# A change to a kernel

A Trainium2 kernel in raw Bass for eight cores. Each change is traced through the code before it is run; then its result is given, and at the end why.

## The inputs

From the reference program:

~~~python
kernel_name = 'mk_adaln_d1_jaxref_1024_7c2897'
def setup_inputs(seed: int = 0):
    np.random.seed(seed)
    _w = jnp.asarray
    def _L0_attn_setup():
        import jax, jax.numpy as jnp
        import numpy as np
        B, L, D = (4, 4096, 1024)
        NEG_BIG = -1e+30
        def log_g(x):
            return jnp.where(x >= 0.0, jnp.log(jax.nn.relu(x) + 0.5), -jax.nn.softplus(-x))
        key = jax.random.key(seed)
        ks = jax.random.split(key, 4)
        std = np.sqrt(2.0 / D)
        x = jax.random.normal(ks[0], (B, L, D), dtype=jnp.float32)
        W_f = jax.random.normal(ks[1], (D, D), dtype=jnp.float32) * std
        W_i = jax.random.normal(ks[2], (D, D), dtype=jnp.float32) * std
        W_h = jax.random.normal(ks[3], (D, D), dtype=jnp.float32) * std
        b_f = jnp.zeros((D,), dtype=jnp.float32)
        b_i = jnp.zeros((D,), dtype=jnp.float32)
        b_h = jnp.zeros((D,), dtype=jnp.float32)
        return {'x': x, 'W_f': W_f, 'b_f': b_f, 'W_i': W_i, 'b_i': b_i, 'W_h': W_h, 'b_h': b_h}
    _L0_attn_in = _L0_attn_setup()
    def _L0_ffn_setup():
        import jax, jax.numpy as jnp
        import numpy as np
        QB = 127.0
        EPS = 1e-05
        def _ste(x, q):
            return x + jax.lax.stop_gradient(q - x)
        def bitlinear(x, W, b):
            w_scale = jnp.clip(jnp.mean(jnp.abs(W)), EPS, None)
            Wq = _ste(W, jnp.clip(jnp.round(W / w_scale), -1.0, 1.0) * w_scale)
            x_scale = jnp.clip(jnp.max(jnp.abs(x), axis=-1, keepdims=True), EPS, None)
            xq = _ste(x, jnp.clip(jnp.round(x * (QB / x_scale)), -QB - 1.0, QB) * (x_scale / QB))
            return jnp.einsum('bnd,hd->bnh', xq, Wq) + b
        key = jax.random.key(seed)
        k0, k1, k2 = jax.random.split(key, 3)
        B, N, D = (8, 4096, 1024)
        H = int(D * 4.0)
        x = jax.random.normal(k0, (B, N, D), dtype=jnp.float32)
        W1 = jax.random.normal(k1, (H, D), dtype=jnp.float32) * 0.02
        b1 = jnp.zeros((H,), dtype=jnp.float32)
        W2 = jax.random.normal(k2, (D, H), dtype=jnp.float32) * 0.02
        b2 = jnp.zeros((D,), dtype=jnp.float32)
        return {'x': x, 'W1': W1, 'b1': b1, 'W2': W2, 'b2': b2}
    _L0_ffn_in = _L0_ffn_setup()
    _L0_c = _w((lambda *s: np.random.randn(*s).astype(np.float32) * 0.05)(8, 1024))
    _L0_wmod = _w((lambda *s: np.random.randn(*s).astype(np.float32) * 0.05)(1024, 6 * 1024) * (1024 ** -0.5))
    _d = {
        "L0_attn_x": _L0_attn_in["x"],
        "L0_attn_W_f": _L0_attn_in["W_f"],
        "L0_attn_b_f": _L0_attn_in["b_f"],
        "L0_attn_W_i": _L0_attn_in["W_i"],
        "L0_attn_b_i": _L0_attn_in["b_i"],
        "L0_attn_W_h": _L0_attn_in["W_h"],
        "L0_attn_b_h": _L0_attn_in["b_h"],
        "L0_ffn_W1": _L0_ffn_in["W1"],
        "L0_ffn_b1": _L0_ffn_in["b1"],
        "L0_ffn_W2": _L0_ffn_in["W2"],
        "L0_ffn_b2": _L0_ffn_in["b2"],
        "L0_c": _L0_c,
        "L0_wmod": _L0_wmod,
    }
    _x0 = _d["L0_attn_x"]
    _d["L0_attn_x"] = jax.random.normal(jax.random.fold_in(jax.random.key(seed), 1), (8, 2048, 1024), dtype=_x0.dtype)
    del _x0
    return _d
~~~

## The kernel

This version passes the check below. Parts that the changes do not touch are left out, as marked.

~~~python
import numpy as np
import concourse.bass as bass
import concourse.mybir as mybir
from concourse.bass_utils import run_bass_kernel_spmd
F32 = mybir.dt.float32
BF16 = mybir.dt.bfloat16
F16 = mybir.dt.float16
FP8 = mybir.dt.float8e4
U16 = mybir.dt.uint16
AF = mybir.ActivationFunctionType
ALU = mybir.AluOpType
AX = mybir.AxisListType
B, L, D, HID = 8, 2048, 1024, 4096
KC = D // 128
HC = HID // 128
NT = 512
T = L // NT
NP = HC // 2
RING = 12
PRE = 15
# ... lines 21 to 32 left out
def stream_jobs():
    jobs = [("mod", j) for j in range(PRE, 24)]
    n, m = 0, 24
    for half in range(2, 7):
        for c in ABS_PLAN[half]:
            if c == "m":
                jobs.append(("mod", m))
                m += 1
            else:
                jobs.append(("abs", 0, n))
# ... lines 43 to 58 stand in the diff
            s = n % 10
        elif n < t2:
            s = (n - t1) % 5
        else:
            s = (0, 1, 2, 3, 4, 10, 11)[(n - t2) % 7]
# ... lines 64 to 69 left out
def bank_users():
    users = [("st", 0, 0), ("st", 0, 1)]
    for q in range(4 * 2 * T):
        users += [("mix", q, gi) for gi in range(3)]
        t, e = q // 8, q % 8
        if e == (5 if t == 0 else 4) and t < 3:
# ... lines 76 to 89 stand in the diff
    nc = bass.Bass("TRN2", target_bir_lowering=False)
    def din(name, shape, dt=F32):
        return nc.dram_tensor(name, shape, dt, kind="ExternalInput").ap()
    xL = din("xL", [T, 128, KC * NT])
# ... lines 94 to 101 left out
    w2qd = nc.dram_tensor("w2qd", [KC, 128, HC * 128], FP8, kind="Internal").ap()
    def sb(name, shape, dt):
        return nc.alloc_sbuf_tensor(name, shape, dt).ap()
    X = sb("X", [128, T * KC * NT], BF16)
    HS = [sb("HS0", [128, KC * NT], BF16), sb("HS1", [128, KC * NT], BF16)]
    W1Q = sb("W1Q", [128, HC * 1024], FP8)
    RG = [sb("RG%d" % i, [128, 1024], F32) for i in range(5)]
# ... lines 109 to 114 left out
    MB = sb("MB", [128, NT], BF16)
    RB = sb("RB", [128, NT], BF16)
    MSQ = sb("MSQ", [128, NT], F32)
    B127 = sb("B127", [128, NT], BF16)
    BS1a = sb("BS1a", [128, NT], F32)
    SX = sb("SX", [128, 4 * NT], F32)
    LMX = sb("LMX", [128, 2 * NT], BF16)
# ... lines 122 to 126 left out
    GBW = sb("GBW", [128, KC], F32)
# ... lines 128 to 140 left out
    BS1 = [BS1a, SX[:, 0:NT]]
    BS2 = [SX[:, NT:2 * NT], SX[:, 2 * NT:3 * NT]]
    MC = MSQ[:, 0:256].bitcast(BF16)
    DGB = MSQ[:, 256:512].bitcast(BF16)
    SQ = W1Q[:, 24 * 1024:32 * 1024].bitcast(BF16)
    CBC = W1Q[:, 20 * 1024:24 * 1024].bitcast(F32)
    def kib(a, b):
        return R[:, a * 512:b * 512]
    def mw(e):
        return kib(6 * e, 6 * e + 6)
    G = [kib(48, 56).bitcast(F32), kib(56, 64).bitcast(F32)]
    S = [kib(64, 72).bitcast(F32), SX[:]]
    LT = [kib(72, 80).bitcast(F32), kib(80, 88).bitcast(F32)]
    PRM = [W1Q[:, i * 4096:(i + 1) * 4096].bitcast(F32) for i in range(5)]
    PRM += [kib(48 + 4 * i, 52 + 4 * i).bitcast(F32) for i in range(10)]
    H1 = [kib(0, 32), kib(32, 64)]
# ... lines 157 to 168 stand in the diff
    B1V, B2V = CPF[:, 24:56], CPF[:, 56:64]
    for col, val in ((64, EPS_LN), (65, -0.5), (66, -MAGIC), (67, 0.0)):
        nc.const_aps.register(F32, val, CPF[:, col:col + 1])
    def sem(name):
        return nc.alloc_semaphore(name)
    sCN = sem("consts")
    sON = sem("ones")
# ... lines 176 to 183 stand in the diff
    sSil = sem("silu_c")
    sCb = sem("c_copied")
    sMod = sem("mod_done")
# ... lines 187 to 190 left out
    sMn = sem("ln_mean")
    sVr = sem("ln_var")
    sRs = sem("ln_rstd")
# ... lines 194 to 199 left out
    sX2 = sem("x2")
    sAbA = sem("abs_act")
    sAbD = sem("abs_dve")
    sAsum = sem("abs_sum")
    sAmm = sem("abs_mm")
    sWsc = sem("w_scale")
    sTm = sem("tern_round")
    sTq = sem("tern_sign")
# ... lines 208 to 212 left out
    sBv = sem("scale_evac")
    sXq = sem("x_quant")
    sF1 = sem("ffn1_mm")
    sE1 = sem("ffn1_scale")
    sGe = sem("gelu")
    sHq = sem("h_quant")
    sF2 = sem("ffn2_mm")
    sO1 = sem("out_scale")
    sO2 = sem("out_add")
    def xt(t, k=None, n=1):
        o = t * KC * NT
        if k is None:
            return X[:, o:o + KC * NT]
        return X[:, o + k * NT:o + (k + n) * NT]
    def ch(buf, k, n=1):
        return buf[:, k * NT:(k + n) * NT]
    def wide(ap, n):
        return ap.rearrange("p (n c) -> p n c", n=n)
    def rep(ap, n):
        return ap.unsqueeze(1).to_broadcast([128, n, NT])
    def slot(s):
        return MODC[:, s * 8:(s + 1) * 8]
    def ring_slot(n):
        return RG[SLOT[n]]
    def ring_wait(E, n):
        E.wait_ge(sRing[SLOT[n]], 16 * SLOT_N[n])
    def item_abs(m, i):
        return job_index("abs", m, i)
    def item_tern(m, i):
        return job_index("tern", m, i)
    def wait_ring_free(E, n):
# ... lines 244 to 250 stand in the diff
        job = JOBS[p]
        if job[0] == "mod":
            E.wait_ge(sMod, job[1] + 1)
        elif job[0] == "tern":
            E.wait_ge(sTq, 32 * job[1] + job[2] + 1)
# ... lines 256 to 264 left out
    def bank(*user):
        return PS[bank_pos(*user) % 8]
    def wait_bank_free(E, *user):
# ... lines 268 to 273 left out
        elif u[0] == "st" and u[2] == 0:
            E.wait_ge(sMn, u[1] + 1)
        elif u[0] == "st":
            E.wait_ge(sVr, u[1] + 1)
        elif u[0] == "abs":
# ... lines 279 to 284 stand in the diff
            return wmodC[job[1]]
        return (w1T if job[1] == 0 else w2T)[job[2]]
    def sync_program(E):
        def load_item(n):
# ... lines 289 to 327 stand in the diff
        E.dma_start(out=wide(xt(0), KC), in_=wide(xL[0], KC)).then_inc(sX[0], 16)
        E.memset(ONB[:], 1.0)
        E.memset(ONF[:], 1.0).then_inc(sON, 1)
        E.wait_ge(sPr[5], 16)
        E.dma_start(out=mw(0), in_=wmx[0]).then_inc(sMW[0], 16)
        E.wait_ge(sPr[10], 16)
        E.dma_start(out=mw(1), in_=wmx[1]).then_inc(sMW[1], 16)
# ... lines 335 to 337 left out
        E.dma_start(out=wide(xt(1), KC), in_=wide(xL[1], KC)).then_inc(sX[1], 16)
        for e in range(4, KC):
            E.dma_start(out=mw(e), in_=wmx[e]).then_inc(sMW[e], 16)
        ring_wait(E, job_index("mod", 20))
        E.dma_start(out=wide(xt(2), KC), in_=wide(xL[2], KC)).then_inc(sX[2], 16)
        E.wait_ge(sMix, 3 * 10)
        E.dma_start(out=wide(xt(3), KC), in_=wide(xL[3], KC)).then_inc(sX[3], 16)
        def tern_round(m, i):
            n = item_tern(m, i)
            ring_wait(E, n)
            E.wait_ge(sWsc, m + 1)
            E.tensor_scalar(ring_slot(n), ring_slot(n), WSI[:, m:m + 1], MAGIC,
# ... lines 350 to 356 stand in the diff
            for i in range(4):
                tern_round(1, 4 * d + i)
            if d >= 1:
                store_w2q(d - 1)
        store_w2q(KC - 1)
    def tensor_program(E):
        def stats(n, src):
            slot_sq = SQ if n < 5 else HS[(n % 4) % 2]
            b0, b1 = (bank("st", n, 0), bank("st", n, 1)) if n < 5 else (PS[6], PS[7])
            if n < 5:
                wait_bank_free(E, "st", n, 0)
            for k in range(KC):
                E.matmul(b0[:, :], ONB[:], ch(src, k), start=(k == 0), stop=(k == KC - 1))
            if n < 5:
                wait_bank_free(E, "st", n, 1)
            E.wait_ge(sSq, 2 * n + 2)
            for k in range(KC):
                i = E.matmul(b1[:, :], ONB[:], ch(slot_sq, k), start=(k == 0),
                             stop=(k == KC - 1))
            i.then_inc(sSt, 1)
        def abs_sum(m):
            b = bank("abs") if m == 0 else PS[6]
            if m == 0:
                wait_bank_free(E, "abs")
            E.wait_ge(sAsum, m + 1)
            E.matmul(b[:, 0:1], ONF[:], ASUM[:, m:m + 1], start=True,
                     stop=True).then_inc(sAmm, 1)
        def max_transposes(c):
            t = bank("tp") if c == 0 else PS[6]
            if c == 0:
                wait_bank_free(E, "tp")
            E.wait_ge(sMc, c + 1)
            for b in range(4):
                i = E.matmul(t[:, b * 128:(b + 1) * 128], MC[:, b * 128:(b + 1) * 128],
                             IDB[:], start=True, stop=True)
            i.then_inc(sTp, 1)
        def scale_bcast(c):
            b0, b1 = (bank("bc", 0), bank("bc", 1)) if c == 0 else (PS[6], PS[7])
            if c == 0:
                wait_bank_free(E, "bc", 0)
                wait_bank_free(E, "bc", 1)
            E.wait_ge(sDg, c + 1)
            E.matmul(b0[:, :], ONB[:], DGB[:], start=True, stop=True)
            E.matmul(b1[:, :], ONF[:], DGF[c][:], start=True, stop=True).then_inc(sBc, 1)
        def mix_group(q):
# ... lines 402 to 404 left out
            for gi in range(3):
                wait_bank_free(E, "mix", q, gi)
                b = bank("mix", q, gi)
                for k in range(KC):
                    if e == 0 and gi == 0:
                        E.wait_ge(sHh, 8 * t + k + 1)
                    i = E.matmul(b[:, :],
                                 mw(e)[:, gi * 1024 + k * 128:gi * 1024 + (k + 1) * 128],
                                 ch(HS[t % 2], k), start=(k == 0), stop=(k == KC - 1))
                i.then_inc(sMix, 1)
        def ffn1_pair(t, p):
            g = NP * t + p
            bank = 2 * (g % 3)
            if g >= 3:
                E.wait_ge(sE1, g - 2)
# ... lines 420 to 427 stand in the diff
                E.wait_ge(sXq, 2 * (t + 1))
            for c in range(2):
                hc = 2 * p + c
                for k in range(KC):
                    i = E.matmul(PS[bank + c][:, :],
# ... lines 433 to 452 stand in the diff
        E.wait_ge(sX[0], 16)
        stats(0, xt(0))
        for q in range(8 * T):
            t, e = q // 8, q % 8
            mix_group(q)
            if e == (5 if t == 0 else 4) and t < 3:
                stats(t + 1, xt(t + 1))
# ... lines 460 to 469 stand in the diff
            if p == 1:
                E.wait_ge(sBv, 1)
                E.wait_ge(sX2, 16)
                stats(5, xt(1))
            if p == 9:
                E.wait_ge(sMn, 6)
                E.wait_ge(sVr, 6)
                max_transposes(1)
            if p == 12:
                scale_bcast(1)
        for p in range(NP):
            ffn1_pair(1, p)
            if p == 3:
                E.wait_ge(sBv, 2)
# ... lines 484 to 520 stand in the diff
        E.dma_start(out=IDF[:], in_=idn).then_inc(sCN, 16)
        E.wait_ge(sCN, 48)
        E.activation(CBC, CBC, AF.Silu).then_inc(sSil, 1)
        def squares(n, half, src):
            slot_sq = SQ if n < 5 else HS[(n % 4) % 2]
            if 1 <= n < 5:
                E.wait_ge(sSt, n)
            E.activation(ch(slot_sq, 4 * half, 4), src, AF.Square).then_inc(sSq, 1)
        def mean(n):
            E.wait_ge(sSt, n + 1)
            if n >= 1:
                E.wait_ge(sNa, n)
            b = bank("st", n, 0) if n < 5 else PS[6]
            E.activation(MB[:], b[:, :], AF.Identity, scale=1.0 / D)
            E.activation(MSQ[:], b[:, :], AF.Square, scale=1.0 / D).then_inc(sMn, 1)
        def rstd(n):
            E.wait_ge(sVr, n + 1)
            E.activation(MSQ[:], MSQ[:], AF.Ln, bias=EPS_LN).then_inc(sA, ca.up())
            E.wait_ge(sA, ca.n)
            E.activation(RB[:], MSQ[:], AF.Exp, scale=-0.5).then_inc(sRs, 1)
        def evac(q):
            h, e, i = q // 4, q % 8, q % 4
            if i == 0 and h >= 2:
                E.wait_ge(sX2, 4 * (h - 1))
            E.wait_ge(sMix, 3 * q + 1)
            E.activation(ch(S[h % 2], i), bank("mix", q, 0)[:, :], AF.Softplus, scale=-1.0,
                         bias=NBF[:, e:e + 1]).then_inc(sEvA, 1)
            E.wait_ge(sMix, 3 * q + 2)
            E.activation(ch(LT[h % 2], i), bank("mix", q, 1)[:, :], AF.Softplus, scale=-1.0,
                         bias=NBI[:, e:e + 1]).then_inc(sEvA, 1)
            E.wait_ge(sMix, 3 * q + 3)
            E.activation(ch(G[h % 2], i), bank("mix", q, 2)[:, :], AF.Identity,
                         bias=BHP[:, e:e + 1]).then_inc(sEvA, 1)
        def gate_sig(h):
            E.wait_ge(sD, h + 1)
            E.activation(S[h % 2], S[h % 2], AF.Sigmoid, scale=-1.0)
            E.activation(LT[h % 2], G[h % 2], AF.Sigmoid, bias=-0.5).then_inc(sTh, 1)
# ... lines 558 to 562 left out
        def tern_sign(m, i):
            n = item_tern(m, i)
            E.wait_ge(sTm, 32 * m + i + 1)
            if m == 0:
                if i == 20:
                    E.wait_ge(sCb, 1)
# ... lines 569 to 580 stand in the diff
            E.wait_ge(sBc, c + 1)
            b0, b1 = (bank("bc", 0), bank("bc", 1)) if c == 0 else (PS[6], PS[7])
            E.activation(b127, b0[:, :], AF.Identity)
            E.activation(bs[:], b1[:, :], AF.Identity).then_inc(sBv, 1)
        def gelu_pair(t, p):
            g = NP * t + p
# ... lines 587 to 593 stand in the diff
                E.activation(ch(H1[t % 2], hc), ch(ET[g % 2], c), AF.Gelu,
                             bias=B1V[:, hc:hc + 1]).then_inc(sGe, 1)
        E.wait_ge(sX[0], 16)
        squares(0, 0, xt(0, 0, 4))
        squares(0, 1, xt(0, 4, 4))
        mean(0)
        rstd(0)
        n_abs = 0
        n_tern = 0
        for h in range(2 * T):
            t, s = h // 2, h % 2
            for i in range(4):
                evac(4 * h + i)
                if t == 0 and s == 1 and i < 2:
                    if i == 0:
                        E.wait_ge(sX[1], 16)
                    squares(1, i, xt(1, 4 * i, 4))
                if t in (1, 2) and s == 0 and i in (0, 2):
                    if i == 0:
                        E.wait_ge(sX[t + 1], 16)
                    squares(t + 1, i // 2, xt(t + 1, 2 * i, 4))
                if h == 5 and i in (0, 2):
                    if i == 0:
                        E.wait_ge(sX2, 8)
# ... lines 618 to 627 stand in the diff
                    if h == 6:
                        rstd(4)
                    if h >= 1:
                        gate_sig(h - 1)
                    if 2 <= h < 7:
                        for r in range(ABS_PLAN[h].count("a")):
                            while ABS_KIND[n_abs] != "a":
# ... lines 635 to 646 stand in the diff
        E.wait_ge(sX2, 16)
        squares(5, 0, xt(1, 0, 4))
        squares(5, 1, xt(1, 4, 4))
        for p in range(NP):
            gelu_pair(0, p)
            if p < 10:
                tern_sign(0, 12 + 2 * p)
                tern_sign(0, 13 + 2 * p)
# ... lines 655 to 657 left out
            if p == 1:
                mean(5)
            if p == 2:
                rstd(5)
            if p == 11:
                scale_evac(1, BS1[1], B127X)
        for p in range(NP):
            gelu_pair(1, p)
            if p < 10:
                abs_item(1, 12 + 2 * p)
# ... lines 668 to 701 stand in the diff
        def small(i):
            i.then_inc(sV, q_.up())
        def settle():
# ... lines 705 to 710 left out
        def mod_col(j):
            if j < PRE:
                E.wait_ge(sPr[j], 16)
                w = PRM[j]
            else:
                ring_wait(E, job_index("mod", j))
                w = ring_slot(job_index("mod", j))
            c = CBG if j >= 40 else CBC
            E.scalar_tensor_tensor(w[:], w[:], 1.0, c, ALU.mult, ALU.mult,
                                   accum_out=MODC[:, j:j + 1]).then_inc(sMod, 1)
        def var(n):
            E.wait_ge(sMn, n + 1)
            b = bank("st", n, 1) if n < 5 else PS[7]
            E.scalar_tensor_tensor(MSQ[:], b[:, :], 1.0 / D, MSQ[:], ALU.mult,
                                   ALU.subtract).then_inc(sVr, 1)
        def norm_sub(n, half, src):
            buf = HS[(n % 4) % 2]
            E.wait_ge(sRs, n + 1)
            small(E.tensor_tensor(wide(ch(buf, 4 * half, 4), 4), wide(src, 4), rep(MB, 4),
                                  ALU.subtract))
        def norm_mul(n, half, last):
            buf = HS[(n % 4) % 2]
            settle()
            i = E.tensor_tensor(wide(ch(buf, 4 * half, 4), 4), wide(ch(buf, 4 * half, 4), 4),
# ... lines 735 to 739 left out
        def affine(n, k, mul, add, done):
            c = ch(HS[(n % 4) % 2], k)
            E.tensor_scalar(c, c, mul[:, k:k + 1], add[:, k:k + 1], ALU.mult,
                            ALU.add).then_inc(done, 1)
        def sign_floor(dst, src, extra):
            small(E.tensor_scalar(dst[:], src, 0.0, 2.0, ALU.is_ge, ALU.mult))
            small(E.tensor_scalar(TMPa[:], src, -1.0, None, ALU.mult))
            settle()
            small(E.tensor_scalar(dst[:], dst[:], -1.0, extra, ALU.add, ALU.mult))
# ... lines 749 to 761 left out
        def gate_scan(h):
# ... lines 763 to 768 left out
            if t < 3:
                settle()
                small(E.tensor_copy(KL[:, e:e + 4], wide(G[h % 2], 4)[:, :, NT - 1]))
        def gate_x2(h):
# ... lines 773 to 776 left out
            for i in range(4):
                x = xt(t, e + i)
                E.scalar_tensor_tensor(x, ch(G[h % 2], i), GAN[:, e + i:e + i + 1], x, ALU.mult,
                                       ALU.add).then_inc(sX2, 1)
# ... lines 781 to 785 left out
        def abs_total(m):
            if m == 0:
                wait_abs(E, m, ABS_KIND.rindex("d"))
                wait_abs(E, m, ABS_KIND.rindex("a"))
            else:
                wait_abs(E, m, 31)
            E.tensor_reduce(ASUM[:, m:m + 1], ABS[m][:], AX.X, ALU.add).then_inc(sAsum, 1)
        def w_scale(m):
            E.wait_ge(sAmm, m + 1)
            b = bank("abs") if m == 0 else PS[6]
            small(E.tensor_scalar(WSV[:, m:m + 1], b[:, 0:1], 1.0 / (HID * D), EPS_Q,
                                  ALU.mult, ALU.max))
            settle()
            E.reciprocal(WSI[:, m:m + 1], WSV[:, m:m + 1]).then_inc(sWsc, 1)
        mc_ = Count()
        def combine(c, mx):
            settle()
            if c >= 1:
                E.wait_ge(sTp, c)
                E.wait_ge(sBc, c)
            E.tensor_tensor(MC, mx[:, 0:NT], mx[:, NT:2 * NT], ALU.max).then_inc(sMc, mc_.up())
        def scales(c, m):
# ... lines 808 to 810 left out
            b = bank("tp") if c == 0 else PS[6]
# ... lines 812 to 826 left out
            E.tensor_tensor(wide(DGF[c], 4), IDF[:].unsqueeze(1).to_broadcast([128, 4, 128]),
# ... lines 828 to 835 left out
        def h2_norm(n, half):
            t = n - 4
            norm_sub(n, half, xt(t, 4 * half, 4))
            norm_mul(n, half, half == 1)
            if half == 0:
                settle()
            else:
                E.wait_ge(sNa, n + 1)
            for k in range(4 * half, 4 * half + 4):
                affine(n, k, CB1, slot(3), sH2)
        def magnitude(dst, src):
            small(E.tensor_scalar(dst.bitcast(U16), src.bitcast(U16), 0x7FFF, None,
                                  ALU.bitwise_and))
        def h2_max(n):
            buf = HS[(n % 4) % 2]
            tmp = SQ[:, 0:2 * NT] if n == 4 else AB
            E.wait_ge(sH2, 8 * (n - 3))
            E.wait_ge(sMc, mc_.n)
            settle()
            magnitude(LMX[:], ch(buf, 0, 2))
            for k in (2, 4, 6):
                settle()
                magnitude(tmp, ch(buf, k, 2))
                settle()
                small(E.tensor_tensor(LMX[:], LMX[:], tmp, ALU.max))
        def x_quant(t, c):
            E.wait_ge(sBv, c + 1)
            quant(HS[t % 2], 0, B127X, sXq)
            quant(HS[t % 2], 4, B127X, sXq)
        def ffn1_evac(t, p):
            g = NP * t + p
# ... lines 867 to 872 stand in the diff
            E.wait_ge(sGe, 2 * (NP * t + p + 1))
            settle()
            if p == 0:
                E.wait_ge(sMc, mc_.n)
            magnitude(MX if p == 0 else AB, ch(H1[t % 2], 2 * p, 2))
        def h_max(t, p):
            if p >= 1:
                settle()
                small(E.tensor_tensor(MX, MX, AB, ALU.max))
        def ffn1_step(t, p):
            if p >= 2:
                h_mag(t, p - 2)
            ffn1_evac(t, p)
            if p >= 2:
                h_max(t, p - 2)
        def ffn1_rest(t):
            for p in (NP - 2, NP - 1):
                h_mag(t, p)
                h_max(t, p)
        def h_quant(t, c, k):
# ... lines 893 to 905 stand in the diff
                                   ALU.add).then_inc(sO2, 1)
        def plan(h, lo, hi):
            d = sum(ABS_PLAN[k].count("a") + ABS_PLAN[k].count("d") for k in range(2, h))
            m = 24 + sum(ABS_PLAN[k].count("m") for k in range(2, h))
            for n, c in enumerate(ABS_PLAN[h]):
                if c == "m":
                    if lo <= n < hi:
                        mod_col(m)
# ... lines 914 to 918 left out
        def ln1_norm(n):
            for half in range(2):
                norm_sub(n, half, xt(n, 4 * half, 4))
                norm_mul(n, half, half == 1)
                if half == 0:
                    settle()
                else:
                    E.wait_ge(sNa, n + 1)
                for k in range(4 * half, 4 * half + 4):
                    affine(n, k, CA1, slot(0), sHh)
        E.wait_ge(sSil, 1)
        for j in range(6):
            mod_col(j)
        var(0)
        for j in range(6, 9):
            mod_col(j)
        for half in range(2):
            norm_sub(0, half, xt(0, 4 * half, 4))
            norm_mul(0, half, half == 1)
        for j in range(9, 16):
            mod_col(j)
# ... lines 940 to 944 left out
            affine(0, k, CA1, slot(0), sHh)
        for h in range(1, 2 * T):
# ... lines 947 to 956 stand in the diff
                sign_floor(GAN, slot(2), -1.0)
                E.tensor_tensor(GAN[:], GAN[:], TMPa[:], ALU.mult).then_inc(sGa, 1)
                gate_x2(0)
            elif h < 6:
                if s == 1:
                    var(t + 1)
                    plan(h, 0, 1)
                    ln1_norm(t + 1)
# ... lines 965 to 978 left out
            elif h == 6:
                var(4)
                plan(6, 0, 2)
                h2_norm(4, 0)
                h2_norm(4, 1)
                gate_v(5)
# ... lines 985 to 1000 stand in the diff
            ffn1_step(0, p)
            if p == 2:
                var(5)
            if p == 3:
                h2_norm(5, 0)
            if p == 4:
                h2_norm(5, 1)
            if p == 5:
                h2_max(5)
                combine(1, LMX)
# ... lines 1011 to 1016 left out
            if p == 9:
                scales(1, 0)
            if p == 10:
                gate_x2(7)
            if p == 12:
                x_quant(1, 1)
        ffn1_rest(0)
        combine(2, MX)
        for p in range(NP):
            ffn1_step(1, p)
            if p == 3:
# ... lines 1028 to 1040 stand in the diff
        small(E.tensor_tensor(GB[:], GB[:], TMPa[:], ALU.mult))
        settle()
# ... lines 1043 to 1084 stand in the diff
        block.scalar(scalar_program)
        block.tensor(tensor_program)
        block.gpsimd(gpsimd_program)
    return nc
_NC_CACHE = None
def kernel(L0_attn_x, L0_attn_W_f, L0_attn_b_f, L0_attn_W_i, L0_attn_b_i,
# ... lines 1091 to 1121 left out
    def cols(v, n):
        return v.reshape(n, 128).T
    constv = np.broadcast_to(np.array([EPS_LN, 1.0, -MAGIC, 0.0], np.float32), (128, 4))
    in_maps = []
    for b in range(B):
        m = dict(shared)
        m["xL"] = np.ascontiguousarray(
            x[b].T.reshape(KC, 128, T, NT).transpose(2, 1, 0, 3).reshape(T, 128, KC * NT))
# ... lines 1130 to 1138 left out
    for b in range(B):
        oi = np.asarray(res.results[b]["out_img"], dtype=np.float32)
        outs.append(np.ascontiguousarray(oi.reshape(D, L).T))
    return np.stack(outs, axis=0)
~~~

## The check

Each version is built for the chip and then run in the instruction-level simulator with its race detector on. The run must end, and the outputs must be finite and agree with the reference within bounds. A version can fail by a data race, a semaphore race, a deadlock, NaN or inf, wrong values, a read of memory that it has not written, or a refusal by the build. The simulator fills memory that was never written with NaN and refuses most reads of bytes that still belong to an earlier tile.

## Change 1, to the kernel above

~~~diff
--- before.py
+++ after.py
@@ -43,16 +43,15 @@
                 n += 1
     jobs += [("tern", 0, i) for i in range(32)]
     jobs += [("abs", 1, i) for i in range(32)]
-    jobs += [("tern", 1, i) for i in range(4)]
-    for i in range(8):
-        jobs += [("mod", 40 + i), ("tern", 1, 4 + i)]
-    jobs += [("tern", 1, i) for i in range(12, 32)]
+    jobs += [("tern", 1, i) for i in range(8)]
+    jobs += [("mod", 40 + i) for i in range(8)]
+    jobs += [("tern", 1, i) for i in range(8, 32)]
     return jobs
 JOBS = stream_jobs()
 def job_index(kind, *args):
     return JOBS.index((kind,) + args)
 def slot_table():
-    t1, t2 = job_index("tern", 0, 0), job_index("tern", 1, 0)
+    t1, t2 = job_index("tern", 0, 0), job_index("mod", 40)
     slots, count, prev, last = [], [], [], {}
     for n in range(len(JOBS)):
         if n < t1:
@@ -76,14 +75,16 @@
             users += [("st", t + 1, 0), ("st", t + 1, 1)]
         if q == 8 * 2 + 7:
             users += [("st", 4, 0), ("st", 4, 1)]
-        if q == 8 * 3 + 3:
+        if q == 8 * 3 + 6:
             users += [("abs",)]
-        if q == 8 * 3 + 6:
-            users += [("tp",)]
         if q == 8 * 3 + 7:
-            users += [("bc", 0), ("bc", 1)]
+            users += [("tp",), ("bc", 0), ("bc", 1)]
     return users
 USERS = bank_users()
+def ffn2_order():
+    return [(2 * ph + t, 4 * half + d) for ph in range(2) for half in range(2)
+            for t in range(2) for d in range(4)]
+F2ORDER = ffn2_order()
 def bank_pos(*user):
     return USERS.index(user)
 def build_nc():
@@ -157,12 +158,13 @@
     ET = [kib(64, 68).bitcast(F32), kib(68, 72).bitcast(F32)]
     MX, AB = kib(72, 74), kib(74, 76)
     OT = [kib(76, 78).bitcast(F32), kib(78, 80).bitcast(F32)]
-    W2S = [kib(80, 84).bitcast(FP8), kib(84, 88).bitcast(FP8)]
+    W2S = [kib(80, 84).bitcast(FP8), kib(84, 88).bitcast(FP8),
+           kib(64, 68).bitcast(FP8), kib(68, 72).bitcast(FP8)]
     CBG = kib(76, 80).bitcast(F32)
     B127X = LMX[:, 0:NT]
     RG += [W1Q[:, i * 4096:(i + 1) * 4096].bitcast(F32) for i in range(5)]
-    RG += ET
-    DGF = [kib(72, 74).bitcast(F32)] + [SX[:, 3 * NT:4 * NT]] * 7
+    RG += [HS[1][:, 0:2048].bitcast(F32), HS[1][:, 2048:4096].bitcast(F32)]
+    DGF = [SQ[:, 2 * NT:4 * NT].bitcast(F32)] + [SX[:, 3 * NT:4 * NT]] * 7
     PSALL = nc.alloc_psum_tensor("PS", [128, 8 * NT], F32).ap()
     PS = [PSALL[:, i * NT:(i + 1) * NT] for i in range(8)]
     BFV, BIV, BHV = CPF[:, 0:8], CPF[:, 8:16], CPF[:, 16:24]
@@ -176,8 +178,8 @@
     sX = [sem("x_tile%d" % t) for t in range(T)]
     sMW = [sem("mw%d" % e) for e in range(KC)]
     sRing = [sem("ring%d" % i) for i in range(RING)]
-    sWs = [sem("w2q_store%d" % i) for i in range(2)]
-    sWl = [sem("w2q_load%d" % i) for i in range(2)]
+    sWs = [sem("w2q_store%d" % i) for i in range(4)]
+    sWl = [sem("w2q_load%d" % i) for i in range(4)]
     sOD = [sem("out_dma%d" % i) for i in range(2)]
     sV = sem("dve_chain")
     sA = sem("act_chain")
@@ -244,7 +246,7 @@
         p = SLOT_PREV[n]
         if p is None:
             if SLOT[n] >= 10:
-                E.wait_ge(sGe, 64)
+                E.wait_ge(sF1, 2 * NP)
             elif SLOT[n] >= 5:
                 E.wait_ge(sMod, PRE)
             return
@@ -279,6 +281,8 @@
             E.wait_ge(sWsc, 1)
         elif u[0] == "tp":
             E.wait_ge(sDg, 1)
+    def ffn2_bank(n):
+        return PS[(n + 4) % 6 if n < 16 else (n - 14) % 6]
     def job_source(n):
         job = JOBS[n]
         if job[0] == "mod":
@@ -289,39 +293,38 @@
             wait_ring_free(E, n)
             E.dma_start(out=ring_slot(n), in_=job_source(n)).then_inc(sRing[SLOT[n]], 16)
         def store_out(n):
-            t, d = n // KC, n % KC
+            t, d = F2ORDER[n]
             E.wait_ge(sO2, n + 1)
             E.dma_start(out=out_img[d][:, t * NT:(t + 1) * NT],
                         in_=OT[n % 2]).then_inc(sOD[n % 2], 16)
-        def load_w2q(n):
-            d = n % KC
-            E.wait_ge(sF2, n - 1)
-            E.wait_ge(sWs[d % 2], 16 * (KC // 2))
-            E.dma_start(out=W2S[n % 2], in_=w2qd[d]).then_inc(sWl[n % 2], 16)
+        def load_w2q(d):
+            E.wait_ge(sF2, 13 + d if d < 4 else 17 + d)
+            if d in (2, 3):
+                E.wait_ge(sGe, 128)
+            E.wait_ge(sWs[d % 4], 16 * (1 + d // 4))
+            E.dma_start(out=W2S[d % 4], in_=w2qd[d]).then_inc(sWl[d % 4], 16)
         E.dma_start(out=CBC, in_=cB).then_inc(sCN, 16)
         for j in range(PRE):
             E.dma_start(out=PRM[j], in_=wmodC[j]).then_inc(sPr[j], 16)
-        t2 = item_tern(1, 0)
-        for n in range(t2):
+        for n in range(item_tern(1, 16)):
             if JOBS[n] == ("mod", 16):
                 E.wait_ge(sMW[6], 16)
             load_item(n)
-        n = t2
-        for d in range(KC):
-            while n < len(JOBS) and (JOBS[n][0] == "mod" or JOBS[n][2] < 4 * (d + 1)):
-                load_item(n)
-                n += 1
-            if d >= 2:
-                store_out(d - 2)
-        store_out(KC - 2)
-        load_w2q(KC)
-        store_out(KC - 1)
-        for n in range(KC + 1, T * KC):
-            load_w2q(n)
-            if n >= KC + 2:
-                store_out(n - 2)
-        store_out(T * KC - 2)
-        store_out(T * KC - 1)
+        for d in range(4, KC):
+            for i in range(4):
+                load_item(item_tern(1, 4 * d + i))
+            store_out(d - 4)
+        for n in range(4, 16):
+            store_out(n)
+        for d in range(4):
+            load_w2q(d)
+        for n in range(16, 20):
+            store_out(n)
+        for n in range(20, 24):
+            load_w2q(n - 16)
+            store_out(n)
+        for n in range(24, 32):
+            store_out(n)
         E.wait_ge(sOD[0], 16 * (T * KC // 2))
         E.wait_ge(sOD[1], 16 * (T * KC // 2))
     def gpsimd_program(E):
@@ -350,7 +353,7 @@
                             ALU.mult, ALU.add).then_inc(sTm, 1)
         def store_w2q(d):
             E.wait_ge(sTq, 32 + 4 * (d + 1))
-            E.dma_start(out=w2qd[d], in_=W2S[d % 2]).then_inc(sWs[d % 2], 16)
+            E.dma_start(out=w2qd[d], in_=W2S[d % 4]).then_inc(sWs[d % 4], 16)
         for i in range(32):
             tern_round(0, i)
         for d in range(KC):
@@ -420,8 +423,8 @@
             else:
                 E.wait_ge(sEvA, 96)
                 E.wait_ge(sBv, 1)
-            if bank == 4 and t >= 2:
-                E.wait_ge(sO1, 8 * (t - 1))
+            if t == 2 and p < 3:
+                E.wait_ge(sO1, (14, 16, 12)[p])
             if t == 0:
                 E.wait_ge(sTq, 2 * p + 2)
             if p == 0:
@@ -433,20 +436,20 @@
                                  W1Q[:, hc * 1024 + k * 128:hc * 1024 + (k + 1) * 128],
                                  ch(HS[t % 2], k), start=(k == 0), stop=(k == KC - 1))
             i.then_inc(sF1, 1)
-        def ffn2_group(t, d):
-            n = KC * t + d
-            if n >= 2:
-                E.wait_ge(sO1, n - 1)
-            if d < 2 and t < 3:
-                E.wait_ge(sE1, (30, 48, 63)[t])
-            if t == 0:
+        def ffn2_group(n):
+            t, d = F2ORDER[n]
+            if n % 16 < 6:
+                E.wait_ge(sE1, 32 * (n // 16) + 30 + n % 16 // 2)
+            else:
+                E.wait_ge(sO1, n - 5)
+            if n < 16:
                 E.wait_ge(sTq, 32 + 4 * (d + 1))
             else:
-                E.wait_ge(sWl[n % 2], 16 * ((n - KC) // 2 + 1))
+                E.wait_ge(sWl[d % 4], 16 * (1 + d // 4))
             for kc in range(HC):
                 if d == 0 and kc % 4 == 0:
                     E.wait_ge(sHq, 8 * t + kc // 4 + 1)
-                i = E.matmul(PS[4 + n % 2][:, :], W2S[n % 2][:, kc * 128:(kc + 1) * 128],
+                i = E.matmul(ffn2_bank(n)[:, :], W2S[d % 4][:, kc * 128:(kc + 1) * 128],
                              ch(H1[t % 2], kc), start=(kc == 0), stop=(kc == HC - 1))
             i.then_inc(sF2, 1)
         E.wait_ge(sON, 1)
@@ -460,10 +463,9 @@
             if q == 23:
                 E.wait_ge(sX2, 8)
                 stats(4, xt(0))
-            if q == 27:
+            if q == 30:
                 abs_sum(0)
-            if q == 30:
-                max_transposes(0)
+        max_transposes(0)
         scale_bcast(0)
         for p in range(NP):
             ffn1_pair(0, p)
@@ -484,37 +486,52 @@
                 max_transposes(2)
             if p == 6:
                 scale_bcast(2)
-        E.wait_ge(sBv, 3)
-        abs_sum(1)
-        E.wait_ge(sWsc, 2)
-        E.wait_ge(sX2, 24)
-        stats(6, xt(2))
-        for t in range(T):
-            for d in range(KC):
-                ffn2_group(t, d)
-                if t < 2 and d == 0:
-                    E.wait_ge(sMn, 7 + t)
-                    E.wait_ge(sVr, 7 + t)
-                    max_transposes(3 + 2 * t)
-                if t < 2 and d == 1:
-                    scale_bcast(3 + 2 * t)
-                if t < 2 and d == 3:
-                    E.wait_ge(sBv, 4 + 2 * t)
-                    max_transposes(4 + 2 * t)
-                if t < 2 and d == 4:
-                    scale_bcast(4 + 2 * t)
-                if t == 2 and d == 0:
-                    E.wait_ge(sBv, 7)
-                    max_transposes(7)
-                if t == 2 and d == 1:
-                    scale_bcast(7)
-            if t < 2:
-                for p in range(NP):
-                    ffn1_pair(t + 2, p)
-                    if t == 0 and p == 12:
-                        E.wait_ge(sBv, 5)
-                        E.wait_ge(sX2, 32)
-                        stats(7, xt(3))
+            if p == 12:
+                E.wait_ge(sBv, 3)
+                abs_sum(1)
+        for n in range(16):
+            ffn2_group(n)
+            if n == 0:
+                E.wait_ge(sWsc, 2)
+                max_transposes(3)
+            if n == 1:
+                scale_bcast(3)
+            if n == 3:
+                E.wait_ge(sBv, 4)
+                E.wait_ge(sX2, 24)
+                stats(6, xt(2))
+            if n == 7:
+                E.wait_ge(sMn, 7)
+                E.wait_ge(sVr, 7)
+                max_transposes(4)
+            if n == 8:
+                scale_bcast(4)
+            if n == 10:
+                E.wait_ge(sBv, 5)
+                E.wait_ge(sX2, 32)
+                stats(7, xt(3))
+            if n == 14:
+                E.wait_ge(sMn, 8)
+                E.wait_ge(sVr, 8)
+                max_transposes(5)
+            if n == 15:
+                scale_bcast(5)
+        for p in range(NP):
+            ffn1_pair(2, p)
+        for p in range(NP):
+            ffn1_pair(3, p)
+            if p == 3:
+                E.wait_ge(sBv, 6)
+                max_transposes(6)
+            if p == 6:
+                scale_bcast(6)
+        for n in range(16, 32):
+            ffn2_group(n)
+            if n == 16:
+                E.wait_ge(sBv, 7)
+                max_transposes(7)
+            if n == 17:
+                scale_bcast(7)
     def scalar_program(E):
         ca = Count()
         E.dma_start(out=CPF[:], in_=cpack).then_inc(sCN, 16)
@@ -569,12 +586,14 @@
                 dst = W1Q[:, i * 1024:(i + 1) * 1024]
             else:
                 d = i // 4
-                dst = W2S[d % 2][:, (i % 4) * 1024:(i % 4 + 1) * 1024]
+                dst = W2S[d % 4][:, (i % 4) * 1024:(i % 4 + 1) * 1024]
                 if i % 4 == 0:
                     E.wait_ge(sX2, 32)
                     if d >= 2:
-                        E.wait_ge(sF2, d - 1)
-                        E.wait_ge(sWs[d % 2], 16 * (d // 2))
+                        E.wait_ge(sGe, 64)
+                    if d >= 4:
+                        E.wait_ge(sF2, d + 1)
+                        E.wait_ge(sWs[d % 4], 16)
             E.activation(dst, ring_slot(n), AF.Sign, bias=-MAGIC,
                          saturate=False).then_inc(sTq, 1)
         def scale_evac(c, bs, b127):
@@ -587,7 +606,7 @@
             if p == 0 and t == 1:
                 E.wait_ge(sX2, 32)
             if p == 0 and t >= 2:
-                E.wait_ge(sF2, 8 * (t - 1))
+                E.wait_ge(sF2, 12 if t == 2 else 16)
             E.wait_ge(sE1, g + 1)
             for c in range(2):
                 hc = 2 * p + c
@@ -618,10 +637,10 @@
                     squares(4, i // 2, xt(0, 2 * i, 4))
                 if h == 6 and i == 0:
                     mean(4)
-                if h == 1 and i == 2:
-                    mean(1)
-                    rstd(1)
-                if i == 1:
+                if i == 1 and h < 7:
+                    if h == 1:
+                        mean(1)
+                        rstd(1)
                     if t in (1, 2) and s == 1:
                         mean(t + 1)
                         rstd(t + 1)
@@ -635,12 +654,12 @@
                                 n_abs += 1
                             abs_item(0, n_abs)
                             n_abs += 1
-                    if h == 7:
-                        for n in range(4):
-                            tern_sign(0, n)
+        gate_sig(6)
+        for n in range(4):
+            tern_sign(0, n)
+        scale_evac(0, BS1[0], B127X)
         for n in range(4, 8):
             tern_sign(0, n)
-        scale_evac(0, BS1[0], B127X)
         gate_sig(7)
         for n in range(8, 12):
             tern_sign(0, n)
@@ -668,34 +687,35 @@
                 abs_item(1, 13 + 2 * p)
             if p == 5:
                 scale_evac(2, BS2[0], B127[:])
-            if p in (11, 12):
-                if p == 11:
-                    E.wait_ge(sX2, 24)
-                squares(6, p - 11, xt(2, 4 * (p - 11), 4))
-        tern_sign(1, 0)
-        tern_sign(1, 1)
+            if p >= 14:
+                tern_sign(1, 2 * (p - 14))
+                tern_sign(1, 2 * (p - 14) + 1)
+        for n in range(4, 12):
+            tern_sign(1, n)
+        scale_evac(3, BS2[1], B127[:])
+        for n in range(12, 16):
+            tern_sign(1, n)
+        E.wait_ge(sX2, 24)
+        squares(6, 0, xt(2, 0, 4))
+        squares(6, 1, xt(2, 4, 4))
         mean(6)
-        tern_sign(1, 2)
-        tern_sign(1, 3)
         rstd(6)
-        for d in range(1, KC):
-            for i in range(4):
-                tern_sign(1, 4 * d + i)
-                if d == 2 and i == 1:
-                    scale_evac(3, BS2[1], B127[:])
-                if d == 5 and i == 1:
-                    scale_evac(4, BS1[0], B127X)
+        for n in range(16, 32):
+            tern_sign(1, n)
+        scale_evac(4, BS1[0], B127X)
+        E.wait_ge(sTq, 64)
+        E.wait_ge(sX2, 32)
+        squares(7, 0, xt(3, 0, 4))
+        squares(7, 1, xt(3, 4, 4))
+        mean(7)
+        rstd(7)
+        scale_evac(5, BS1[1], B127X)
         for p in range(NP):
             gelu_pair(2, p)
-            if p in (7, 8):
-                squares(7, p - 7, xt(3, 4 * (p - 7), 4))
-            if p == 13:
-                mean(7)
-        rstd(7)
-        scale_evac(5, BS2[0], B127[:])
-        scale_evac(6, BS1[1], B127X)
         for p in range(NP):
             gelu_pair(3, p)
+            if p == 5:
+                scale_evac(6, BS2[0], B127[:])
         scale_evac(7, BS2[1], B127[:])
     def vector_program(E):
         q_ = Count()
@@ -867,6 +887,9 @@
             E.wait_ge(sF1, g + 1)
             if g >= 2:
                 E.wait_ge(sGe, 2 * (g - 1))
+            if g in (32, 33):
+                E.wait_ge(sF2, 16)
+                E.wait_ge(sWs[g % 2 + 2], 32)
             E.tensor_tensor(wide(ET[g % 2], 2), wide(PSALL[:, 1024 * (g % 3):1024 * (g % 3) + 1024], 2),
                             rep(BS1[t % 2], 2), ALU.mult).then_inc(sE1, 1)
         def h_mag(t, p):
@@ -893,13 +916,13 @@
             if k == 0:
                 E.wait_ge(sBv, c + 1)
             quant(H1[t % 2], 4 * k, B127, sHq)
-        def out_evac(t, d):
-            n = KC * t + d
+        def out_evac(n):
+            t, d = F2ORDER[n]
             o = OT[n % 2]
             E.wait_ge(sF2, n + 1)
             if n >= 2:
                 E.wait_ge(sOD[n % 2], 16 * (n // 2))
-            E.scalar_tensor_tensor(o, PS[4 + n % 2][:, :], GBW[:, d:d + 1], BS2[t % 2][:],
+            E.scalar_tensor_tensor(o, ffn2_bank(n)[:, :], GBW[:, d:d + 1], BS2[t % 2][:],
                                    ALU.mult, ALU.mult).then_inc(sO1, 1)
             E.wait_ge(sO1, n + 1)
             E.scalar_tensor_tensor(o, xt(t, d), B2G[:, d:d + 1], o, ALU.add,
@@ -947,10 +970,10 @@
             t, s = h // 2, h % 2
             gate_sub(h - 1)
             if h == 1:
+                var(1)
+                ln1_norm(1)
                 gate_v(0)
                 gate_scan(0)
-                var(1)
-                ln1_norm(1)
                 for j in range(16, 24):
                     mod_col(j)
                 E.wait_ge(sMod, 24)
@@ -985,16 +1008,16 @@
                 gate_scan(5)
                 gate_x2(5)
                 plan(6, 2, 10)
+                h2_max(4)
+                combine(0, LMX)
                 abs_total(0)
             else:
-                h2_max(4)
                 w_scale(0)
-                combine(0, LMX)
+                scales(0, 0)
+                x_quant(0, 0)
                 gate_v(6)
                 E.tensor_copy(CBG, CBC).then_inc(sCb, 1)
-                scales(0, 0)
                 gate_sub(7)
-                x_quant(0, 0)
         gate_scan(6)
         settle()
         for p in range(NP):
@@ -1028,13 +1051,16 @@
                 scales(2, 1)
             if 7 <= p < 15:
                 h_quant(0, 2, p - 7)
-        abs_total(1)
+            if p == 11:
+                abs_total(1)
+            if p == 13:
+                w_scale(1)
         ffn1_rest(1)
-        w_scale(1)
-        var(6)
-        E.wait_ge(sRs, 7)
         combine(3, MX)
-        for j in range(40, 48):
+        for j in range(40, 44):
+            mod_col(j)
+        scales(3, 1)
+        for j in range(44, 48):
             mod_col(j)
         E.wait_ge(sMod, 48)
         sign_floor(GB, slot(5), 1.0)
@@ -1043,42 +1069,52 @@
         small(E.tensor_tensor(B2G[:], GB[:], B2V, ALU.mult))
         small(E.tensor_scalar(GBW[:], GB[:], WSV[:, 1:2], None, ALU.mult))
         settle()
-        for t in range(T):
-            for d in range(KC):
-                if t < 2 and d == 1:
-                    scales(3 + 2 * t, 1)
-                if t < 2 and d == 4:
-                    scales(4 + 2 * t, 0)
-                if t == 2 and d == 1:
-                    scales(7, 1)
-                out_evac(t, d)
-                if t < 2 and d == 0:
-                    h2_norm(6 + t, 0)
-                if t < 2 and d == 1:
-                    h2_norm(6 + t, 1)
-                if t < 2 and d == 2:
-                    h2_max(6 + t)
-                    combine(4 + 2 * t, LMX)
-                if t < 2 and d in (3, 4, 5):
-                    h_quant(t + 1, 3 + 2 * t, d - 3)
-                if t < 2 and d == 6:
-                    x_quant(2 + t, 4 + 2 * t)
-                if t < 2 and d == 7:
-                    h_quant(t + 1, 3 + 2 * t, 3)
-                if t == 2 and 2 <= d < 6:
-                    h_quant(3, 7, 2 * d - 4)
-                    h_quant(3, 7, 2 * d - 3)
-            if t < 2:
-                for p in range(NP):
-                    ffn1_step(t + 2, p)
-                    if p in (3, 5, 7, 9):
-                        h_quant(t + 1, 3 + 2 * t, 4 + (p - 3) // 2)
-                    if t == 0 and p == 14:
-                        var(7)
-                ffn1_rest(t + 2)
-                if t == 0:
-                    E.wait_ge(sRs, 8)
-                combine(5 + 2 * t, MX)
+        for n in range(16):
+            if n < 4:
+                h_quant(1, 3, 2 * n)
+                h_quant(1, 3, 2 * n + 1)
+            if n == 4:
+                var(6)
+            out_evac(n)
+            if n in (4, 5):
+                h2_norm(6, n - 4)
+            if n == 6:
+                h2_max(6)
+                combine(4, LMX)
+            if n == 7:
+                scales(4, 0)
+            if n == 9:
+                x_quant(2, 4)
+            if n == 10:
+                var(7)
+            if n in (11, 12):
+                h2_norm(7, n - 11)
+            if n == 13:
+                h2_max(7)
+                combine(5, LMX)
+            if n == 14:
+                scales(5, 0)
+        for p in range(NP):
+            ffn1_step(2, p)
+            if p == 1:
+                x_quant(3, 5)
+        ffn1_rest(2)
+        combine(6, MX)
+        for p in range(NP):
+            ffn1_step(3, p)
+            if p == 3:
+                scales(6, 1)
+            if 7 <= p < 15:
+                h_quant(2, 6, p - 7)
+        ffn1_rest(3)
+        combine(7, MX)
+        for n in range(16, 32):
+            if n == 17:
+                scales(7, 1)
+            out_evac(n)
+            if 17 <= n < 21:
+                h_quant(3, 7, 2 * (n - 17))
+                h_quant(3, 7, 2 * (n - 17) + 1)
     with nc.Block() as block:
         block.sync(sync_program)
         block.vector(vector_program)
~~~

### Trace

1. Hunks in diff order.
 - `stream_jobs` and `slot_table`: the tail of JOBS becomes tern(1,0..7), mod 40..47, tern(1,8..31), and t2 becomes the index of mod 40.
 - `bank_users`: abs moves to after q=30; tp to after q=31, ahead of bc. `ffn2_order` is new.
 - `W2S` becomes four buffers, two of them over ET. Ring slots 10 and 11 move to HS[1]. DGF[0] moves into SQ.
 - `sWs` and `sWl` become four semaphores each. First use of slots 10 and 11 waits for sF1.
 - Sync: new load and store order, and `load_w2q(d)`.
 - GpSimd: `store_w2q` uses d%4.
 - PE: `ffn2_group(n)` rotates over six banks; a new schedule for stats, transposes and broadcasts.
 - ACT: new order of tern_sign, squares, mean, rstd and scale_evac.
 - DVE: waits on ET for g=32 and 33, `out_evac(n)`, and a reordered h loop and tail.

2. Banks in the mix phase. Positions: st0 takes 2, mix through q=30 takes 93, st1..st4 take 8, so abs is 103, bank 7. Mix 31 is 104..106 (banks 0..2), tp 107 (bank 3), bc 108 and 109 (banks 4, 5). PE issues in this order: `if q == 30: abs_sum(0)`, mix 31, `max_transposes(0)`, `scale_bcast(0)`. The first FFN1 pair waits for `sEvA` 96 and `sBv` 1, so these banks have been read by then. Closed.

3. FFN2 banks. n=0,1 use banks 4,5, last used by g=29, and wait for sE1 30. n=2,3 use 0,1 (g=30) and wait for 31. n=4,5 use 2,3 and wait for 32. n=6 uses bank 4 again and waits for sO1 1. n=16 uses bank 2 (g=61) and waits for 62. For t=2, p=0 takes banks 4,5, last used by n=12,13, and waits for sO1 14; p=1 takes 0,1 (n=14,15) and waits for 16; p=2 takes 2,3 (n=10,11) and waits for 12. All agree.

4. The h loop. At h=1, i=1 ACT issues both halves of squares(1) before `mean(1)`; PE runs stats(1) after q=5, and DVE's `var(1)` follows only gate_sub(0). No cycle. At h=7 DVE waits in `scales(0, 0)` for transposes after q=31. ACT's evacs up to 31 need sX2 24, reached by `gate_x2(5)` at h=6, and, through `abs_sum(0)` ahead of mix 31, sAsum 1, given by `abs_total(0)` at h=6 too. Then `gate_sig(6)`, four signs and `scale_evac(0,...)` release `x_quant(0, 0)`. Closed. DGF[0] covers W1Q rows of items 26 and 27, signed only at p=7 of gelu t=0, after sBv 1.

5. Operand sizes. HS[1][:, 0:2048] in bf16 is 1024 fp32, a full ring slot. SQ[:, 2*NT:4*NT] is 512 fp32. Both fit.

6. Slots in the tail of the ring, with idx counted from mod 40: mods are idx 0..7 and tern(1,i) for i>=8 is idx i. The slot is `(0, 1, 2, 3, 4, 10, 11)[(n - t2) % 7]`.
 - mod 40..44 take slots 0..4, mod 45 and 46 take 10 and 11, mod 47 takes 0.
 - tern 8..11 take slots 1..4 after mod 41..44; tern 12 takes 10 after mod 45; tern 13 takes 11; tern 14 takes 0 after mod 47; tern 15 takes 1 after tern 8.
 - tern 16 is 16%7=2, slot 2, after tern 9. tern 23 is 23%7=2, slot 2, after tern 16.
 
 So the load of tern(1,i), i>=15, waits for tern(1,i-7) to be signed: `E.wait_ge(sTq, 32 * job[1] + job[2] + 1)`.

7. Does the first part of this tail move? Signs 0..3 run at gelu p=14,15 of t=1; w_scale(1) at DVE p=13 has given sWsc 2. Signs 4..7 free slots for mods. DVE takes mods 40..43, then `scales(3, 1)`, which needs transposes after group 0; group 0 needs sTq 36 and the h_quants made at p=7..14. Mods 44..47 follow, so tern 8..14 load, ACT signs through 11 and scale_evac(3) gives sBv 4. DVE leaves `h_quant(1, 3, 0)`. ACT signs 12..15. This part moves.

8. Can the sync queue, ACT and DVE meet in a cycle next? Sync loads through tern 15, then runs `for d in range(4, KC):` with four loads and then `store_out(d - 4)`.
 - d=4: loads of 16..19 need signs 9..12, then `store_out(0)`. Reachable.
 - d=5: loads of 20, 21, 22 need signs 13, 14, 15, which ACT issues. The load of 23 needs sign 16, sTq >= 49. `store_out(1)` comes after that load.

9. When does ACT issue sign 16? After signs 12..15 the code has `squares(6, ...)`, `mean(6)`, `rstd(6)`, and only then `for n in range(16, 32): tern_sign(1, n)`. `rstd(6)` begins with `E.wait_ge(sVr, n + 1)`, that is sVr 7. The increment to 7 is made by DVE's `var(6)`.

10. When does DVE issue `var(6)`? In `for n in range(16)`, `if n == 4: var(6)`, after `out_evac(3)`. In `out_evac(3)`, `if n >= 2: E.wait_ge(sOD[n % 2], 16 * (n // 2))` is sOD[1] >= 16. The only DMA that can raise sOD[1] to 16 first is `store_out(1)`, since store_out(3) comes later on the same program.

11. Is the circle closed? Sync at the load of tern 23 waits for sign 16. ACT stands in rstd(6), before sign 16, waiting for sVr 7. DVE stands in out_evac(3), before var(6), waiting for sOD[1] 16. That needs store_out(1), which sync issues only after the load of tern 23. Each program runs its waits in order, and tern(1,16) has no other sign site. No timing breaks this. PE gets past stats(6), and after group 3 it may run on to group 7, but none of its increments feeds sTq, sVr or sOD. GpSimd waits for the ring of tern 23.

12. Does an off-by-one let it through? If tern 23 followed tern 15 it would pass, but the slot list has seven entries and 23-16=7. The initial loop ends before `item_tern(1, 16)`, so 16..23 are indeed loaded inside the d loop. The lines that fill SLOT_PREV are left out; the name and its use in `wait_ring_free` make it the former job of that slot, and any job order that kept the slot safe would need tern 16 signed. The cycle stands.

13. Remaining places. `load_w2q(0)` waits for sF2 13 and sWs[0] 16 only. W2S[0] is also the source of store_w2q(4), whose completion takes sWs[0] to 32, and nothing printed makes the sync queue wait for that before overwriting. `load_w2q(1)` has the same gap against store 5. For d=2,3, sGe 128 follows g=32,33, which wait for sWs 32. The Trainium skill's page on DMA: Bandwidth & Descriptors says only the completion semaphore orders DMAs, so this is an unordered read and write. It lies after n=15, beyond the stop of step 11.

14. Weighing: the circle among sync, ACT and DVE holds on every schedule and is reached at out_evac(3), before the unordered overwrite of W2S[0] and W2S[1] could be issued. The forecast is a run that never ends, with DVE held on sOD[1].

Verdict before the run: it deadlocks (chance of passing: 3 in 100).

### Result

The version deadlocked.

~~~text
DeadlockException: Deadlock detected!
simulate(): machine quiescent with 5 timeline(s) still parked — deadlock:
  Core 0: ACT waits for DVE, DVE waits for SP, SP waits for ACT.
  Core 0: ACT is stuck at I-2578 (EventSemaphore, just before kernel.py:555): ln_var (Sem160) is 6 and must be >= 7. DVE I-1349 (TensorScalarPtr, kernel.py:744) would add 1, but comes 5 instructions after I-1344, where DVE is stuck; 1 more instruction would add to it.
  Core 0: DVE is stuck at I-1344 (EventSemaphore, just before kernel.py:925): out_dma1 (Sem135) is 0 and must be >= 16. SP I-367 (DMACopy, kernel.py:298) would add 16, but comes 3 instructions after I-364, where SP is stuck; 15 more instructions would add to it.
  Core 0: SP is stuck at I-364 (EventSemaphore, just before kernel.py:294): tern_sign (Sem175) is 48 and must be >= 49. ACT I-2587 (Activation, kernel.py:597) would add 1, but comes 9 instructions after I-2578, where ACT is stuck; 15 more instructions would add to it.
  Core 0: PE is stuck at I-4685 (EventSemaphore, just before kernel.py:393): ln_var (Sem160) is 6 and must be >= 7. DVE I-1349 (TensorScalarPtr, kernel.py:744) would add 1, but comes 5 instructions after I-1344, where DVE is stuck; 1 more instruction would add to it.
  Core 0: PL is stuck at I-6316 (EventSemaphore, just before kernel.py:352): ring2 (Sem116) is 368 and must be >= 384. SP I-365 (DMACopy, kernel.py:294) would add 16, but comes 1 instruction after I-364, where SP is stuck; 1 more instruction would add to it.
~~~

## Trying a fix

Steps 8 to 11 found the stop. SP waits for `tern_sign` 49 (it is 48), ACT in `rstd(6)` for `ln_var` 7, and DVE in `out_evac(3)` for `out_dma1` 16, which `store_out(1)` gives behind the load of tern 23. Step 13 found the early `load_w2q`. Step 7's rule fails again at group 20, whose `sHq` 32 follows `out_evac(20)`.

~~~diff
--- before.py
+++ after.py
@@ -302,5 +302,5 @@
             if d in (2, 3):
                 E.wait_ge(sGe, 128)
-            E.wait_ge(sWs[d % 4], 16 * (1 + d // 4))
+            E.wait_ge(sWs[d % 4], 32)
             E.dma_start(out=W2S[d % 4], in_=w2qd[d]).then_inc(sWl[d % 4], 16)
         E.dma_start(out=CBC, in_=cB).then_inc(sCN, 16)
@@ -312,7 +312,7 @@
             load_item(n)
         for d in range(4, KC):
+            store_out(d - 4)
             for i in range(4):
                 load_item(item_tern(1, 4 * d + i))
-            store_out(d - 4)
         for n in range(4, 16):
             store_out(n)
@@ -1112,8 +1112,8 @@
             if n == 17:
                 scales(7, 1)
-            out_evac(n)
             if 17 <= n < 21:
                 h_quant(3, 7, 2 * (n - 17))
                 h_quant(3, 7, 2 * (n - 17) + 1)
+            out_evac(n)
     with nc.Block() as block:
         block.sync(sync_program)
~~~

`store_out(1)` now needs only group 1, so DVE reaches `var(6)` and ACT reaches sign 16. Stores 2 and 3 come before loads whose signs need at most `sF2` 7, and group 6 needs only `sO1` 1. A count of 32 covers stores 4 to 7 before W2S is reloaded. All `h_quant(3, 7, ...)` calls now precede `out_evac(20)`. The risk is a race in the HS[1] slots or the late phases, which the stop hid. Chance of passing: 77 in 100.

The patched version passed the check.

The run confirms that the stop is gone and that the patched version passes; it was not run on a chip. It cures the fault. The other two hunks were not tested alone. "`store_out(1)` now needs only group 1" is false: it waits for `sO2` 2 and stands behind four loads. "group 6 needs only `sO1` 1" is false too: it also waits for `sTq` 44. "Step 7's rule fails again" is loose: step 7 found the `sHq` wait of group 0 met, so nothing had failed there. Each four of loads 16 to 31 now stands behind one more output store. Moving sign 16 between the two `squares(6, ...)` calls and `rstd(6)` could also break the first circle, though this was not run. Before the squares it would not serve: sign 16 waits for `sF2` 5, and group 4 stands behind `stats(6, xt(2))`, which waits for those squares.

## Why change 1 failed

The rule comes from the code: each engine program meets its `wait_ge` calls in order, so a program must not wait for something that stands, through the others, behind its own later instruction. Before the change, DVE ran `var(6)` ahead of every output evacuation, so the statistics of `rstd(6)` did not depend on an output store.

The second stop, which no run reached, breaks the same rule: an evacuation must not stand before the quantisation that its own group needs. The old order made all `h_quant(3, 7, ...)` calls during t = 2, before any group of t = 3.

The overwrite of `W2S` needs the completed store that reads it. The old `load_w2q` waited for all the stores of its buffer, `16 * (KC // 2)`.

A chip would hang too: the waits can never be met, which the Trainium skill's page on debugging hangs lists as a cause.

The trace in hindsight. The trace's forecast was right. Steps 6 and 8 to 11 decided it, and the message bears them out. PE parked on `ln_var` and the Pool parked on `ring2` also fit step 11.

Step 13's closing survey missed the second deadlock at `out_evac(20)`. The overwrite of `W2S[0]` and `W2S[1]` that it named was not reached by the failing run; the patched version lacks it, since it asks `sWs` 32 for every d.

Step 12 rested on the left-out SLOT_PREV lines; the message settles that doubt. Step 4's wait inside `scales` is also left out.

To carry over. When loads and stores on one queue are reordered, for each load find the job that frees its ring slot and trace what that job needs, down to stores that stand behind the same load.
